# A change to a kernel

A Trainium2 kernel in raw Bass. Each change is traced through the code before it is run; then its result is given, and at the end why.

## The inputs

From the reference program:

~~~python
kernel_name = 'mk_flamingo_gated_d4_seqx_r8_20a6da'
~~~

The reference program's inputs, by name, type and shape:

~~~text
x: float32 [4, 256, 256]
ctx_1024: float32 [4, 256, 128]
fside_BxS2xS2_0: float32 [4, 256, 256]
g_xattn: float32 [4]
g_ffn: float32 [4]
L0_xattn_Wq: float32 [128, 128]
L0_xattn_bq: float32 [128]
L0_xattn_Wk: float32 [128, 128]
L0_xattn_bk: float32 [128]
L0_ffn_gate_W_packed: int32 [2048, 128]
L0_ffn_gate_scales: float32 [2048, 8]
L0_ffn_up_W_packed: int32 [2048, 128]
L0_ffn_up_scales: float32 [2048, 8]
L0_ffn_down_W_packed: int32 [256, 1024]
L0_ffn_down_scales: float32 [256, 64]
L1_ffn_Wr: float32 [16, 256]
L1_ffn_bias: float32 [16]
L1_ffn_Wg: float32 [16, 256, 128]
L1_ffn_Wu: float32 [16, 256, 128]
L1_ffn_Wd: float32 [16, 128, 256]
L1_ffn_sWg: float32 [256, 128]
L1_ffn_sWu: float32 [256, 128]
L1_ffn_sWd: float32 [128, 256]
L2_xattn_Wq: float32 [256, 256]
L2_xattn_bq: float32 [256]
L2_xattn_Wk: float32 [128, 256]
L2_xattn_bk: float32 [256]
L2_xattn_Wv: float32 [128, 256]
L2_xattn_bv: float32 [256]
L2_xattn_Wkv_dca: float32 [128, 512]
L2_xattn_bkv_dca: float32 [512]
L2_xattn_qn_w: float32 [16]
L2_xattn_qn_b: float32 [16]
L2_xattn_kn_w: float32 [16]
L2_xattn_kn_b: float32 [16]
L2_xattn_kn_dca_w: float32 [16]
L2_xattn_kn_dca_b: float32 [16]
L2_xattn_Wo: float32 [256, 256]
L2_xattn_bo: float32 [256]
L2_ffn_ln_w: float32 [256]
L2_ffn_ln_b: float32 [256]
L2_ffn_W1: float32 [1024, 256]
L2_ffn_b1: float32 [1024]
L2_ffn_W2: float32 [256, 1024]
L2_ffn_b2: float32 [256]
L3_xattn_in_proj_w: float32 [256, 128]
L3_xattn_conv_w: float32 [256, 1, 4]
L3_xattn_conv_b: float32 [256]
L3_xattn_x_proj_w: float32 [40, 256]
L3_xattn_dt_proj_w: float32 [256, 8]
L3_xattn_dt_proj_b: float32 [256]
L3_xattn_A_log: float32 [256, 16]
L3_xattn_D: float32 [256]
L3_ffn_gate_w: float32 [8, 256]
L3_ffn_gate_proj: float32 [8, 176, 256]
L3_ffn_up_proj: float32 [8, 176, 256]
L3_ffn_down_proj: float32 [8, 256, 176]
~~~

## The kernel

This version passes the check below. Parts that the changes do not touch are left out, as marked.

~~~python
from contextlib import ExitStack
import concourse.bass as bass
from concourse import mybir
P = 128
B, S, D, C = 4, 256, 256, 128
T = B * S
NT = T // P
KD = D // P
HALF = T // 2
TPH = HALF // P
LN_EPS = 1e-5
ROUND = 12582912.0
# ... lines 13 to 18 left out
U32 = mybir.dt.uint32
I32 = mybir.dt.int32
# ... lines 21 to 23 left out
class Steps:
    def __init__(self, eng, sem):
        self.eng, self.sem, self.n = eng, sem, 0
    def mark(self, ins):
        ins.then_inc(self.sem, 1)
        self.n += 1
    def settle(self):
        self.eng.wait_ge(self.sem, self.n)
    def link(self, ins):
        self.mark(ins)
        self.settle()
def build(nc, a, out):
    with ExitStack() as ctx:
        def sb(name, shape, dt=F32):
            return ctx.enter_context(nc.sbuf_tensor(name, shape, dt))
        s_out = ctx.enter_context(nc.semaphore("out_stored"))
        held = []
        def sem(name):
            held.append(nc.alloc_semaphore(name=name))
            return held[-1]
        def give_back():
            with nc.Block(f"give_back_{len(held)}") as block:
                @block.gpsimd
                def _(pool):
                    nc.clear_and_free_semaphores(held)
            held.clear()
        ps = ctx.enter_context(nc.psum_tensor("ps", [P, 8, 512], F32))
        psb = ps[:, :, :].rearrange("p b n -> p (b n)").bitcast(BF16).rearrange("p (b n) -> p b n", b=8)
        x = sb("x", [P, NT, D])
        h = sb("h", [P, NT, D])
        hT = sb("hT", [P, KD, T])
        ctxT = sb("ctxT", [P, T])
        yssm = sb("yssm", [P, KD, T])
        ident = sb("ident", [P, P])
        identb = sb("identb", [P, P], BF16)
        iota = sb("iota", [P, P])
        pcol = sb("pcol", [P, 1])
        cnt1 = sb("cnt1", [P, P])
        tri, ones = sb("tri", [P, P], BF16), sb("ones", [P, P], BF16)
        tg = sb("tg", [P, 8])
        lnst = sb("lnst", [P, NT, 6])
        lnmv = sb("lnmv", [P, NT, 2])
        lnsd = sb("lnsd", [P, 2, NT])
        W1q = sb("W1q", [P, KD, 4 * D], BF16)
        W2q = sb("W2q", [P, 4 * D // P, D], BF16)
        regA = sb("regA", [P, 12288])
# ... lines 70 to 76 stand in the diff
        regB = low.enter_context(nc.sbuf_tensor("regB", [P, WORDS_B], F32))
        high = ExitStack()
        regC = high.enter_context(nc.sbuf_tensor("regC", [P, WORDS_C], F32, side="right"))
        class Arena:
            def __init__(self, *regs):
                self.regs = [[r, 0, r.shape[1]] for r in regs]
            def take(self, shape, dt=F32):
                n = 1
                for s in shape:
                    n *= s
                words = n if dt in (F32, I32, U32) else (n + 1) // 2
                words = (words + 7) // 8 * 8
                for r in self.regs:
                    if r[1] + words <= r[2]:
                        v = r[0][:, r[1]:r[1] + (n if dt in (F32, I32, U32) else n // 2)]
                        r[1] += words
                        break
                else:
                    raise ValueError(f"arena full for {shape}: {[(q[1], q[2]) for q in self.regs]}")
                if dt != F32:
                    v = v.bitcast(dt)
                if len(shape) > 1:
                    names = "abcde"[:len(shape)]
                    v = v.rearrange(f"p ({' '.join(names)}) -> p {' '.join(names)}",
                                    **{k: s for k, s in zip(names[1:], shape[1:])})
                return v
        def count_up(dve, v):
            v.link(nc.vector.memset(cnt1[:, :], 1.0))
            v.link(nc.vector.tensor_tensor_scan(iota[:, :], cnt1[:, :], cnt1[:, :], -1.0, ALU.mult, ALU.add))
            v.link(nc.vector.tensor_tensor(cnt1[:, :], ident[:, :], iota[:, :], ALU.mult))
            v.link(nc.vector.tensor_reduce(pcol[:, :], cnt1[:, :], AX.X, ALU.add))
        def norm_on_vector(dve, v, s_var, s_sd, s_h, interleave=False, src=x, dst=h):
            for t in range(NT):
                v.mark(nc.vector.bn_stats(lnst[:, t, :], src[:, t, :]))
            v.settle()
            for t in range(NT):
                v.mark(nc.vector.bn_aggr(lnmv[:, t, :], lnst[:, t, :]))
            v.settle()
# ... lines 115 to 143 left out
        raw = [regB[:, i * 2048:(i + 1) * 2048].bitcast(I32) for i in range(3)]
# ... lines 145 to 152 left out
        def dequant_on_vector(dve, v, dq, s_pk, pieces):
            code, sign = dq
            for n in pieces:
# ... lines 156 to 158 left out
                v.mark(nc.vector.tensor_scalar(code, lo16, 9 - 4 * par, 0x0E00,
                                               ALU.logical_shift_left, ALU.bitwise_and))
                v.link(nc.vector.tensor_scalar(sign, lo16, 12 - 4 * par, 0x8000,
                                               ALU.logical_shift_left, ALU.bitwise_and))
# ... lines 163 to 171 left out
        def stage0():
# ... lines 173 to 179 left out
            s_c, s_x, s_in = sem("s0_context"), sem("s0_x"), sem("s0_constants")
            s_var, s_sd, s_h = sem("s0_var"), sem("s0_sd"), sem("s0_h")
            s_proj, s_qk, s_en, s_mx = sem("s0_proj"), sem("s0_qk"), sem("s0_en"), sem("s0_mx")
            s_exp, s_att, s_hTp, s_hT = sem("s0_exp"), sem("s0_att"), sem("s0_hTp"), sem("s0_hT")
            s_pk = [sem(f"s0_pk{i}") for i in range(3)]
            s_aTp, s_aT, s_mix, s_v = sem("s0_aTp"), sem("s0_aT"), sem("s0_mix"), sem("s0_v")
            s_tg = sem("s0_gates")
# ... lines 187 to 282 left out
        def stage1():
# ... lines 284 to 303 left out
            s_var, s_sd, s_h, s_hTp, s_hT = (sem("s1_" + n) for n in ("var", "sd", "h", "hTp", "hT"))
            s_gu, s_gel, s_itm, s_down, s_add, s_v = (sem("s1_" + n) for n in ("gu", "gel", "itm", "down", "add", "v"))
            s_b, s_c, s_bu, s_dA, s_ready, s_scan, s_hc, s_y = (
                sem("s1_" + n) for n in ("brow", "crow", "bu", "dA", "ready", "scan", "hc", "y"))
            s_w, s_xi, s_xc, s_u, s_z, s_xp, s_bcs, s_pre, s_e, s_dt, s_max, s_A, s_skip = (
                sem("m_" + n) for n in "w xi xc u z xp bcs pre e dt max A skip".split())
# ... lines 310 to 320 left out
            with nc.Block("stage1") as block:
# ... lines 322 to 372 left out
                def _(pe):
                    def row(g, j):
# ... lines 375 to 380 left out
                        nc.tensor.matmul(ps[:, 6 + j, :], selb[0:3 * NBC, r:r + 1].broadcast_to([3 * NBC, P]),
# ... lines 382 to 452 left out
                def _(dve):
                    v = Steps(dve, s_v)
                    norm_on_vector(dve, v, s_var, s_sd, s_h, interleave=True)
                    def convolve(k):
# ... lines 457 to 460 left out
                        for q in range(TAPS - 1):
                            ins = nc.vector.scalar_tensor_tensor(o, xpad[:, k, :, q:q + S], cw[:, k, q:q + 1], o,
# ... lines 463 to 467 left out
                    def split_rows_1():
                        dve.wait_ge(s_xp, 1)
                        v.mark(nc.vector.tensor_copy(dtl[R:R + DTR, :], pair[R:R + DTR, :]))
# ... lines 471 to 473 left out
                    def split_rows_2():
                        v.link(nc.vector.tensor_tensor(bcf[0:R, :], bcf[0:R, :], bc2[0:R, :], ALU.subtract))
                        v.mark(nc.vector.tensor_copy(bcs[0:NBC, :], bc1[0:NBC, :]))
                        v.mark(nc.vector.tensor_copy(bcs[NBC:2 * NBC, :], bc2[NBC:2 * NBC, :]))
                        v.mark(nc.vector.tensor_copy(bcs[2 * NBC:R, :], bcf[2 * NBC:R, :]))
                        v.settle()
# ... lines 480 to 497 left out
                    v.mark(nc.vector.memset(xpad[:, :, :, 0:TAPS - 1], 0.0))
# ... lines 499 to 502 left out
                    def add_half(hf):
                        dve.wait_ge(s_down, NHC * (hf + 1))
                        for i in range(2):
                            xv = x[:, hf * TPH + 2 * i:hf * TPH + 2 * i + 2, :]
                            ins = nc.vector.scalar_tensor_tensor(xv, ps[:, i, :].rearrange("p (t n) -> p t n", t=2),
                                                                 tg[:, 4:5], xv, ALU.mult, ALU.add)
                        ins.then_inc(s_add, 1)
                    def scan_group(g):
                        hf, n = divmod(g, NST)
                        dve.wait_ge(s_b, g + 1)
                        for k in range(KD):
                            v.mark(nc.vector.tensor_tensor(dBu[:, k, :], half(du, k, hf), ps[:, 6, :], ALU.mult))
                        v.settle()
                        dve.sem_inc(s_bu, 1)
                        dve.wait_ge(s_dA, KD * (g + 1))
                        for k in range(KD):
                            v.mark(nc.vector.tensor_tensor_scan(hs[:, k, :], dA[:, g % RD, k].rearrange("p b l -> p (b l)"),
                                                                dBu[:, k, :], 0.0, ALU.mult, ALU.add))
                        v.settle()
# ... lines 522 to 525 left out
                        for k in range(KD):
                            ins = nc.vector.tensor_tensor(hc[:, g % 2, k, :], hs[:, k, :], ps[:, 7, :], ALU.mult)
# ... lines 528 to 574 left out
        def stage2():
# ... lines 576 to 594 left out
            (s_var, s_sd, s_h, s_hTp, s_hT, s_fs, s_v, s_am, s_s, s_xs, s_xsP, s_q, s_qP, s_qT, s_mm, s_rowP, s_row,
             s_gus, s_sil, s_am2, s_s2, s_as, s_asP, s_q2, s_q2P, s_q2T, s_mm2, s_row2P, s_row2, s_tokx, s_tokw, s_rec, s_sc) = (
                sem("s2_" + n) for n in ("var sd h hTp hT fs v am s xs xsP q qP qT mm rowP row gus sil am2 s2 as asP q2 "
# ... lines 598 to 604 left out
            with nc.Block("stage2") as block:
# ... lines 606 to 644 left out
                def _(pe):
# ... lines 646 to 656 left out
                    for j in range(2):
                        pe.wait_ge(s_q, j + 1)
                        turn_on_tensor(pe, qb[:, j], 4 * j, None, None, s_qP, dst_psum=psb, idn=identb)
                        if j == 0:
                            pe.wait_ge(s_tokx, 1)
                            pe.wait_ge(s_qT, 4)
                            for t in range(NT):
                                m = nc.tensor.matmul(ps[:, t // 4, (t % 4) * P:(t % 4 + 1) * P],
                                                     tok[:, 0, 1, t:t + 1].broadcast_to([P, P]), ident[:, :],
# ... lines 666 to 683 left out
                    for j in range(2):
                        if j == 1:
                            pe.wait_ge(s_tokw, 1)
                            for t in range(NT):
                                m = nc.tensor.matmul(ps[:, 6 + t // 4, (t % 4) * P:(t % 4 + 1) * P],
                                                     tok2[:, 1, 1, t:t + 1].broadcast_to([P, P]), ident[:, :],
# ... lines 690 to 703 left out
                def _(dve):
# ... lines 705 to 719 left out
                    def round_rows(r, src, tk, q, qb_, s_done):
                        dve.wait_ge(s_rec, r + 1)
                        for t in range(NT // 2):
                            v.mark(nc.vector.tensor_scalar(q[:, t, :], src[:, t, :], tk[:, 2, t:t + 1], None, ALU.mult))
                        v.settle()
# ... lines 725 to 729 left out
                    v.mark(nc.vector.tensor_reduce(am[:, 1, :], segs(fsT), AX.X, ALU.max, apply_absolute_value=True))
# ... lines 731 to 734 left out
                    nc.vector.tensor_tensor(segs(xs), segs(hT[:, :, :]), am[:, 0, :].unsqueeze(2).broadcast_to([P, NT, S]),
                                            ALU.mult).then_inc(s_xs, 1)
                    nc.vector.tensor_tensor(segs(ws), segs(fsT), am[:, 2, :].unsqueeze(2).broadcast_to([P, NT, S]),
# ... lines 738 to 744 left out
                    for b in range(B):
                        dve.wait_ge(s_mm, b + 1)
                        for o in range(2):
                            v.mark(nc.vector.scalar_tensor_tensor(
                                gu[:, b, o, :], ps[:, b, o * S:(o + 1) * S], tok[:, 1, 1, 2 * b + o:2 * b + o + 1],
                                rows[:, 0, b * S:(b + 1) * S], ALU.mult, ALU.mult))
                    v.settle()
                    v.link(nc.vector.tensor_reduce(am2[:, 1, :], tiles(ctxT[:, :], S), AX.X, ALU.max,
                                                   apply_absolute_value=True))
                    v.settle()
# ... lines 755 to 759 left out
                    nc.vector.tensor_tensor(tiles(as2, S), tiles(aT, S), am2[:, 0, :].unsqueeze(2).broadcast_to([P, B, S]),
                                            ALU.mult).then_inc(s_as, 1)
                    nc.vector.tensor_tensor(tiles(wd2, S), tiles(ctxT[:, :], S),
                                            am2[:, 2, :].unsqueeze(2).broadcast_to([P, B, S]), ALU.mult).then_inc(s_as, 1)
# ... lines 764 to 769 left out
                    for b in range(B):
                        dve.wait_ge(s_mm2, b + 1)
                        for o in range(2):
                            t = 2 * b + o
                            v.mark(nc.vector.scalar_tensor_tensor(
                                res[:, t * D:(t + 1) * D], ps[:, b, o * D:(o + 1) * D], tok2[:, 0, 1, t:t + 1],
                                rows[:, 1, b * S:(b + 1) * S], ALU.mult, ALU.mult))
                        v.settle()
# ... lines 778 to 780 left out
        def stage6():
            ar = Arena(regC)
            sil, gated = ar.take([NT, D]), ar.take([NT, D])
            s_var, s_sd, s_h, s_sil, s_gt, s_gP, s_v = (sem("s6_" + n) for n in ("var sd h sil gt gP v").split())
# ... lines 785 to 840 left out
        def mx_scales(v, src, am):
            n = src.shape[1]
            v.link(nc.vector.tensor_reduce(am[:, 0, 0:n], src, AX.X, ALU.max, apply_absolute_value=True))
            e = am[:, 0, 0:n].bitcast(I32)
            v.link(nc.vector.tensor_scalar(e, e, 0x7F800000, None, ALU.bitwise_and))
            v.mark(nc.vector.tensor_scalar(am[:, 1, 0:n], am[:, 0, 0:n], 2.0 ** -100, ROUND / 64, ALU.max, ALU.mult))
            v.link(nc.vector.tensor_scalar(am[:, 2, 0:n], am[:, 0, 0:n], 2.0 ** -100, 127 / 64, ALU.max, ALU.mult))
        def mx_wide(am, c, n):
            return am[:, c, 0:n].unsqueeze(2).broadcast_to([P, n, BLK])
        def mx_wide(am, c, n):
            return am[:, c, 0:n].unsqueeze(2).broadcast_to([P, n, BLK])
# ... lines 852 to 894 left out
        def moe_stage(tag, E, NC, W, router, gate_col, s_weights, loads, ar, parts, sel_name,
# ... lines 896 to 901 left out
            top, idx, idf, wk = ar.take([NT, 8]), ar.take([NT, 8], U32), ar.take([NT, 2]), ar.take([NT, 2])
# ... lines 903 to 905 left out
            if with_w5:
                raw5, wq5, tmp5, am5 = ar.take([2, KD * FF]), ar.take([2, KD * FF], BF16), ar.take([QW]), ar.take([3, QW // BLK])
                s_wq, s_wqT = sem(f"{tag}_wq"), sem(f"{tag}_wqT")
            (s_var, s_sd, s_h, s_hTp, s_hT, s_v, s_lg, s_ein, s_exp, s_comb, s_cTp, s_cT, s_gu, s_gel, s_itm, s_down,
             s_add, s_tw, s_hL, s_wH, s_wL, s_sl, s_sel, s_zero) = (sem(f"{tag}_" + n) for n in (
# ... lines 911 to 915 left out
            over = lambda v: v.unsqueeze(2).broadcast_to([P, NT, E])
            with nc.Block(tag) as block:
# ... lines 918 to 972 left out
                def _(pe):
# ... lines 974 to 996 left out
                    def token_weights(u):
                        hf, c = divmod(u, NC)
                        if routed(u):
                            rows = (selS[0:KC, c:c + 1].broadcast_to([KC, P]) if shared
# ... lines 1001 to 1033 left out
                def _(dve):
# ... lines 1035 to 1047 left out
                    if shared:
                        v.link(nc.vector.tensor_tensor(lg, psl, bias[:, :].unsqueeze(1).broadcast_to([P, NT, E]), ALU.add))
# ... lines 1050 to 1057 left out
                    for t in range(NT):
                        v.mark(nc.vector.max(top[:, t, :], lg[:, t, :]))
                    v.settle()
                    for t in range(NT):
                        v.mark(nc.vector.max_index(idx[:, t, :], top[:, t, :], lg[:, t, :]))
                    v.settle()
                    v.link(nc.vector.tensor_copy(idf, idx[:, :, 0:2]))
                    if shared:
# ... lines 1066 to 1068 left out
                        v.link(nc.vector.tensor_tensor(wk, top[:, :, 0:2], col[:, 1, :].unsqueeze(2).broadcast_to([P, NT, 2]),
# ... lines 1070 to 1076 left out
                    it = iota[:, 0:E].unsqueeze(1).broadcast_to([P, NT, E])
                    for k, dst in ((0, comb), (1, hit)):
                        v.link(nc.vector.tensor_tensor(dst, it, over(idf[:, :, k]), ALU.is_equal))
# ... lines 1080 to 1085 left out
                    def add_half(hf):
                        dve.wait_ge(s_down, NC * (hf + 1))
                        for i in range(2):
                            xv = x[:, hf * TPH + 2 * i:hf * TPH + 2 * i + 2, :]
                            ins = nc.vector.scalar_tensor_tensor(xv, ps[:, i, :].rearrange("p (t n) -> p t n", t=2),
# ... lines 1091 to 1097 left out
                        v.link(nc.vector.tensor_tensor(o, gel[:, u % 2, :], ps[:, 3 + 2 * (u % 2), :], ALU.mult))
                        if routed(u):
                            dve.wait_ge(s_tw, sum(routed(w) for w in range(u + 1)))
                            v.link(nc.vector.tensor_tensor(o, o, ps[:, 6 + u % 2, :], ALU.mult))
                        v.link(nc.vector.tensor_copy(iP[HI][:, u % 2, :], o))
                        nc.vector.tensor_tensor(iP[LO][:, u % 2, :], o, iP[HI][:, u % 2, :].bitcast(F32),
                                                ALU.subtract).then_inc(s_itm, 1)
                        if u == NC:
                            add_half(0)
                        if with_w5:
                            quantize_w5(dve, v, u, raw5, wq5, tmp5, am5, s_wq)
                    add_half(1)
        def sparse_moe(tag, E, F, NB, W, WE, router, gate_col, s_weights, loads, ar, shared=False, bias=None,
                       with_w5=False, store=False):
            FT = -(-F // P)
            fsize = [min(P, F - i * P) for i in range(FT)]
            GU = 2 * F
            DOWN = KD * GU
            NG, NY = 4, 4
            NR = 2 * NT
            lg, ex = ar.take([NT, E]), ar.take([NT, E])
            top, idx, idf, wk = ar.take([NT, 8]), ar.take([NT, 8], U32), ar.take([NT, 2]), ar.take([NT, 2])
            col = ar.take([3, NT])
            oh = ar.take([2, NT, E])
            both = ar.take([NT, E], BF16)
            unit = ar.take([E])
            cnti, nbi = ar.take([E], I32), ar.take([E], I32)
            nbf, ends, starts = ar.take([E]), ar.take([E]), ar.take([E])
            base = ar.take([NT, E])
            picked = ar.take([2, NT, E])
            slotf, rowf, blkf = ar.take([2, NT]), ar.take([2, NT]), ar.take([2, NT])
            sloti, blki = ar.take([2, NT], I32), ar.take([2, NT], I32)
            ohr = ar.take([NR, P], BF16)
# ... lines 1131 to 1137 stand in the diff
            xT = ar.take([2, KD, P])
            sil, itm = ar.take([2, F]), ar.take([2, F])
            iT = ar.take([2, FT, P])
            yo = ar.take([NY, D])
            yk = ar.take([2, NT, D])
            if with_w5:
                raw5, wq5, tmp5, am5 = ar.take([2, KD * FF]), ar.take([2, KD * FF], BF16), ar.take([QW]), ar.take([3, QW // BLK])
                s_wq, s_wqT = sem(f"{tag}_wq"), sem(f"{tag}_wqT")
            NS = NT if shared else 0
            (s_var, s_sd, s_h, s_hTp, s_hT, s_v, s_lg, s_ein, s_exp, s_hrow, s_unit, s_both, s_rank, s_tokr, s_ohr, s_inv, s_eb, s_rid,
             s_xTp, s_xT, s_gu, s_sil, s_itm, s_iTp, s_iT, s_y, s_yo, s_x) = (sem(f"{tag}_" + n) for n in (
                 "var sd h hTp hT v lg ein exp hrow unit both rank tokr ohr inv eb rid "
# ... lines 1150 to 1156 stand in the diff
                @block.sync
                def _(sp):
                    if with_w5:
                        load_w5(sp, raw5)
                    for i in range(2):
# ... lines 1162 to 1170 stand in the diff
                            sp.dma_start(xrows[:, hf * TPH:(hf + 1) * TPH, :],
                                         x[:, hf * TPH:(hf + 1) * TPH, :]).then_inc(s_out, 16)
                        sp.wait_ge(s_out, 32)
                @block.gpsimd
# ... lines 1175 to 1192 stand in the diff
                def _(act):
                    norm_on_scalar(act, s_var, s_sd)
                    for i in range(NT // 2):
                        act.wait_ge(s_hTp, i + 1)
                        nc.scalar.copy(hT[:, :, i * 2 * P:(i + 1) * 2 * P], turned(2 + i)).then_inc(s_hT, 1)
                    act.wait_ge(s_ein, 1)
                    if shared:
                        nc.scalar.activation(ex, lg, ACT.Exp).then_inc(s_exp, 1)
                    else:
                        nc.scalar.activation(col[:, 1, :], col[:, 0, :], ACT.Exp).then_inc(s_exp, 1)
                    def keep_x(u):
                        act.wait_ge(s_xTp, u + 1)
                        if u >= 2:
                            act.wait_ge(s_gu, u - 1)
                        nc.scalar.copy(xT[:, u % 2].rearrange("p k n -> p (k n)"),
                                       ps[:, block_banks(u)[0], 0:KD * P]).then_inc(s_xT, 1)
                    def silu(u):
                        act.wait_ge(s_gu, u + 1)
                        if u >= 2:
                            act.wait_ge(s_itm, u - 1)
                        nc.scalar.activation(sil[:, u % 2, :], ps[:, block_banks(u)[1], 0:F], ACT.Silu).then_inc(s_sil, 1)
                    for i in range(NB + 1):
                        if i < NB:
                            keep_x(i)
                        if i >= 1:
                            silu(i - 1)
                    for u in range(NB, NB + NS):
                        silu(u)
                    if with_w5:
                        keep_w5(act, s_wqT)
                @block.tensor
                def _(pe):
                    turn_on_tensor(pe, h, 2, s_h, lambda t: t + 1, s_hTp)
# ... lines 1226 to 1249 left out
                    def turn_rows(u):
                        pe.wait_ge(s_got[u % NG], 16 * (u // NG + 1))
                        if u >= 2:
                            pe.wait_ge(s_xT, u - 1)
                        for k in range(KD):
                            m = nc.tensor.transpose(ps[:, block_banks(u)[0], k * P:(k + 1) * P], xg[:, u % NG, k * P:(k + 1) * P],
                                                    ident[:, :])
                        m.then_inc(s_xTp, 1)
                    def gate_up(u, at):
                        if u < NB:
# ... lines 1260 to 1262 left out
                        for k in range(KD):
                            lhs = xT[:, u % 2, k, :] if u < NB else hT[:, k, (u - NB) * P:(u - NB + 1) * P]
                            m = nc.tensor.matmul(ps[:, block_banks(u)[1], 0:GU], lhs, W[:, bass.ds(at + k * GU, GU)],
# ... lines 1266 to 1271 left out
                        for i, n in enumerate(fsize):
                            m = nc.tensor.transpose(ps[0:n, block_banks(u)[2], i * P:(i + 1) * P], itm[:, u % 2, i * P:i * P + n],
                                                    ident[:, :])
                        m.then_inc(s_iTp, 1)
                    def down(u, at):
                        pe.wait_ge(s_iT, FT * (u + 1))
                        if 2 <= u < NB:
                            pe.wait_ge(s_yo, u - 1)
                        elif u >= NB + 2:
                            pe.wait_ge(s_x, u - NB - 1)
                        elif u >= NB:
                            pe.wait_ge(s_xT, NB)
                        for i, n in enumerate(fsize):
                            m = nc.tensor.matmul(ps[:, block_banks(u)[3], 0:D], iT[0:n, u % 2, i, :],
                                                 W[0:n, bass.ds(at + DOWN + i * D, D)], start=i == 0, stop=i == FT - 1)
                        m.then_inc(s_y, 1)
                    at = {}
                    for i in range(NB + NS + 3):
                        if i < NB:
                            at[i] = nc.tensor.value_load(ebi[0:1, i:i + 1], min_val=0, max_val=(E - 1) * WE)
                            turn_rows(i)
                        elif i < NB + NS:
                            at[i] = E * WE
                        if 1 <= i <= NB + NS:
                            gate_up(i - 1, at[i - 1])
                        if 2 <= i <= NB + NS + 1:
                            turn_hidden(i - 2)
                        if i >= 3:
                            down(i - 3, at[i - 3])
                    if with_w5:
                        turn_w5(pe, wq5, s_wq, s_wqT)
                @block.vector
                def _(dve):
                    v = Steps(dve, s_v)
                    norm_on_vector(dve, v, s_var, s_sd, s_h)
                    nc.vector.tensor_scalar(tri[:, :], iota[:, :], pcol[:, 0:1], None, ALU.is_gt).then_inc(s_unit, 1)
                    nc.vector.memset(ones[:, :], 1.0).then_inc(s_unit, 1)
                    nc.vector.memset(unit, 1.0).then_inc(s_unit, 1)
                    dve.wait_ge(s_lg, 1)
                    psl = ps[:, 6, 0:NT * E].rearrange("p (t e) -> p t e", e=E)
                    if shared:
                        v.link(nc.vector.tensor_tensor(lg, psl, bias[:, :].unsqueeze(1).broadcast_to([P, NT, E]), ALU.add))
                        v.link(nc.vector.tensor_reduce(col[:, 0, :], lg, AX.X, ALU.max))
                        nc.vector.tensor_tensor(lg, lg, over(col[:, 0, :]), ALU.subtract).then_inc(s_ein, 1)
                        dve.wait_ge(s_exp, 1)
                        v.link(nc.vector.tensor_reduce(col[:, 1, :], ex, AX.X, ALU.add))
                        v.link(nc.vector.reciprocal(col[:, 2, :], col[:, 1, :]))
                        v.link(nc.vector.tensor_tensor(lg, ex, over(col[:, 2, :]), ALU.mult))
                    else:
                        v.link(nc.vector.tensor_copy(lg, psl))
                    for t in range(NT):
                        v.mark(nc.vector.max(top[:, t, :], lg[:, t, :]))
                    v.settle()
                    for t in range(NT):
                        v.mark(nc.vector.max_index(idx[:, t, :], top[:, t, :], lg[:, t, :]))
                    v.settle()
                    v.link(nc.vector.tensor_copy(idf, idx[:, :, 0:2]))
                    it = iota[:, 0:E].unsqueeze(1).broadcast_to([P, NT, E])
                    for k in range(2):
                        v.mark(nc.vector.tensor_tensor(oh[:, k], it, over(idf[:, :, k]), ALU.is_equal))
                    v.settle()
                    nc.vector.tensor_tensor(both, oh[:, 0], oh[:, 1], ALU.add).then_inc(s_both, 1)
                    if shared:
                        v.link(nc.vector.tensor_reduce(col[:, 0, :], top[:, :, 0:2], AX.X, ALU.add))
                        v.link(nc.vector.tensor_scalar(col[:, 0, :], col[:, 0, :], 1e-9, None, ALU.add))
                        v.link(nc.vector.reciprocal(col[:, 1, :], col[:, 0, :]))
                        v.link(nc.vector.tensor_tensor(wk, top[:, :, 0:2], col[:, 1, :].unsqueeze(2).broadcast_to([P, NT, 2]),
                                                       ALU.mult))
                    else:
                        nc.vector.tensor_tensor(col[:, 0, :], top[:, :, 1], top[:, :, 0], ALU.subtract).then_inc(s_ein, 1)
                        dve.wait_ge(s_exp, 1)
                        v.link(nc.vector.tensor_scalar(col[:, 2, :], col[:, 1, :], 1.0, None, ALU.add))
                        v.link(nc.vector.reciprocal(wk[:, :, 0], col[:, 2, :]))
                        v.link(nc.vector.tensor_tensor(wk[:, :, 1], wk[:, :, 0], col[:, 1, :], ALU.mult))
                    v.link(nc.vector.tensor_scalar(wk, wk, tg[:, gate_col:gate_col + 1], None, ALU.mult))
                    dve.wait_ge(s_rank, 1)
                    v.link(nc.vector.tensor_scalar(cnti, ps[:, 6, 0:E], float(P - 1), None, ALU.add))
                    v.link(nc.vector.tensor_scalar(nbi, cnti, 7, None, ALU.logical_shift_right))
                    v.link(nc.vector.tensor_copy(nbf, nbi))
                    dve.wait_ge(s_unit, 3)
                    v.link(nc.vector.tensor_tensor_scan(ends, unit, nbf, 0.0, ALU.mult, ALU.add))
                    v.link(nc.vector.tensor_tensor(starts, ends, nbf, ALU.subtract))
                    v.link(nc.vector.scalar_tensor_tensor(base, starts.unsqueeze(1).broadcast_to([P, NT, E]), float(P),
                                                          ps[:, 7, 0:NT * E].rearrange("p (t e) -> p t e", e=E),
                                                          ALU.mult, ALU.add))
                    for k in range(2):
                        v.mark(nc.vector.tensor_tensor(picked[:, k], oh[:, k], base, ALU.mult))
                    v.settle()
                    flat2 = lambda w: w.rearrange("p k t -> p (k t)")
                    v.link(nc.vector.tensor_reduce(flat2(slotf), picked.rearrange("p k t e -> p (k t) e"), AX.X, ALU.add))
                    v.link(nc.vector.tensor_copy(sloti, slotf))
                    v.link(nc.vector.tensor_scalar(blki, sloti, 7, None, ALU.logical_shift_right))
                    v.link(nc.vector.tensor_copy(blkf, blki))
                    v.link(nc.vector.scalar_tensor_tensor(rowf, blkf, -float(P), slotf, ALU.mult, ALU.add))
                    v.link(nc.vector.tensor_tensor(ohb, iota[:, 0:32].unsqueeze(1).broadcast_to([P, NR, 32]),
                                                   flat2(blkf).unsqueeze(2).broadcast_to([P, NR, 32]), ALU.is_equal))
                    nc.vector.tensor_scalar(tokr[:, :, 0, :], ohb, pcol[:, 0:1], None, ALU.mult).then_inc(s_tokr, 1)
# ... lines 1369 to 1375 stand in the diff
                                                rowf[:, k].unsqueeze(2).broadcast_to([P, NT, P]),
                                                ALU.is_equal).then_inc(s_ohr, 1)
                    v.link(nc.vector.tensor_tensor(le, ends.unsqueeze(1).broadcast_to([P, 32, E]),
                                                   iota[:, 0:32].unsqueeze(2).broadcast_to([P, 32, E]), ALU.is_le))
# ... lines 1380 to 1387 stand in the diff
                            dve.wait_ge(s_iTp, u - 1)
                        nc.vector.tensor_tensor(itm[:, u % 2, :], sil[:, u % 2, :], ps[:, block_banks(u)[1], F:GU],
                                                ALU.mult).then_inc(s_itm, 1)
                    def keep_hidden(u):
                        dve.wait_ge(s_iTp, u + 1)
                        if u >= 2:
                            dve.wait_ge(s_y, u - 1)
                        for i, n in enumerate(fsize):
                            nc.vector.tensor_copy(iT[0:n, u % 2, i, :],
                                                  ps[0:n, block_banks(u)[2], i * P:(i + 1) * P]).then_inc(s_iT, 1)
                    def keep_rows(u):
                        dve.wait_ge(s_y, u + 1)
                        if u >= NY:
                            dve.wait_ge(s_st[u % NY], 16 * (u // NY))
                        nc.vector.tensor_copy(yo[:, u % NY, :], ps[:, block_banks(u)[3], 0:D]).then_inc(s_yo, 1)
                    def add_shared(u):
                        t = u - NB
                        dve.wait_ge(s_y, u + 1)
                        nc.vector.scalar_tensor_tensor(x[:, t, :], ps[:, block_banks(u)[3], 0:D], tg[:, gate_col:gate_col + 1],
                                                       x[:, t, :], ALU.mult, ALU.add).then_inc(s_x, 1)
                    for i in range(1, NB + NS + 3):
                        if i <= NB + NS:
                            gated(i - 1)
                        if 2 <= i <= NB + NS + 1:
                            keep_hidden(i - 2)
                        if i >= 3:
                            if i - 3 < NB:
                                keep_rows(i - 3)
                            else:
                                add_shared(i - 3)
# ... lines 1418 to 1424 stand in the diff
                                                              ALU.mult, ALU.add))
                        nc.vector.scalar_tensor_tensor(x[:, t, :], yk[:, 1, t, :], wk[:, t, 1:2], x[:, t, :],
                                                       ALU.mult, ALU.add).then_inc(s_x, 1)
        def stage3():
            sparse_moe("stage3", NE3, P, NB3, W3, UW3, rt3, 5, s_w3, 7, Arena(regA, regC), shared=True, bias=bias3,
                       with_w5=True)
        NH, HD, NDCA = 16, 16, 16
        HPAD = 2 * HD
        SCALE4, EPS4 = HD ** -0.5, 1e-6
        NMAIN = S - NDCA
        VW = 2 * (HD + 1)
        HC, KS, KA = 64, 3 * HD, 3 * HD + 4
        HPB = P // HC
        NBLK = NH // HPB
        def stage4(k4T, q4T, regD):
            ar = Arena(regA, regD, regC)
            qpad, kpad = ar.take([2, 2, NH, HC]), ar.take([2, 2, NH, HC])
            kv = ar.take([NT, 2 * D])
            q = ar.take([NT, D])
            NG = 2 * NH
            sq = ar.take([2, NG * HD])
            vaug = ar.take([NT, NH, VW])
            prob = ar.take([4, 2 * S])
            wq, wkv, wdca, wo = ar.take([KD, D]), ar.take([2 * D]), ar.take([2 * D]), ar.take([KD, D])
            ctxm, ctxd = ar.take([B, P]), ar.take([B, P])
            bkv = ar.take([2, 2 * D])
            bq, bo = ar.take([D]), ar.take([D])
            qn, kn = ar.take([2, HD]), ar.take([2, 2, HD])
            mask = ar.take([2, 2])
            st = ar.take([3, 2, NG])
            dev = ar.take([B, 2, NG])
            rz = ar.take([8])
            pvT = ar.take([2, 2 * S])
# ... lines 1458 to 1460 left out
            (s_var, s_sd, s_h, s_hTp, s_hT, s_wk, s_w, s_v, s_q, s_qe, s_kv, s_kve, s_kb, s_qv, s_qs, s_sqi, s_sq, s_kp, s_qp, s_T, s_Te,
             s_s1, s_mx, s_qm, s_s2, s_p, s_pv, s_pe, s_pt, s_o, s_oP, s_oT, s_fin, s_ctx, s_va) = (
                sem("s4_" + n) for n in ("var sd h hTp hT wk w v q qe kv kve kb qv qs sqi sq kp qp T Te s1 mx qm s2 p pv pe pt o oP oT "
# ... lines 1464 to 1466 left out
            wide = lambda c: c.unsqueeze(2).broadcast_to([P, NG, HD])
# ... lines 1468 to 1472 left out
            with nc.Block("stage4") as block:
# ... lines 1474 to 1491 left out
                def _(pool):
# ... lines 1493 to 1506 left out
                    for par in range(2):
                        for j in range(2):
                            c0 = j * (HD + 1) + HD
                            ones = kpad[:, 0, par, :, KS + j].unsqueeze(1).broadcast_to([P, NT // 2, NH])
                            nc.gpsimd.tensor_copy(vaug[:, par::2, :, c0], ones).then_inc(s_va, 1)
                    def add_biases(b):
# ... lines 1513 to 1516 left out
                        nc.gpsimd.tensor_tensor(q[:, 2 * b:2 * b + 2, :], q[:, 2 * b:2 * b + 2, :],
                                                bq.unsqueeze(1).broadcast_to([P, 2, D]), ALU.add).then_inc(s_kb, 1)
# ... lines 1519 to 1535 left out
                def _(act):
# ... lines 1537 to 1543 left out
                    def squares(b):
                        act.wait_ge(s_sqi, 2 * b + 2)
                        for i, src in enumerate((kview, groups(q))):
                            nc.scalar.activation(sq[:, i, :].rearrange("p (g d) -> p g d", d=HD),
                                                 src[:, NG * b:NG * (b + 1), :], ACT.Square).then_inc(s_sq, 1)
# ... lines 1549 to 1721 left out
                def _(dve):
# ... lines 1723 to 1726 left out
                    def both(b):
                        return [(i, src[:, NG * b:NG * (b + 1), :]) for i, src in enumerate((kview, groups(q)))]
                    def center_heads(b):
# ... lines 1730 to 1732 left out
                        for i, src in both(b):
                            v.mark(nc.vector.tensor_reduce(st[:, 1, i, :], src, AX.X, ALU.add))
                        v.settle()
# ... lines 1736 to 1745 left out
                    def scale_heads(b):
# ... lines 1747 to 1749 left out
                        for i, src in both(b):
                            v.mark(nc.vector.tensor_tensor(src, src, wide(dev[:, b, i, :]), ALU.mult))
                        v.settle()
                    def affine_heads(b):
                        keys = kv[:, 2 * b:2 * b + 2, :].rearrange("p t (g d) -> p t g d", d=HPAD)[:, :, :, 0:HD]
                        queries = both(b)[1][1]
                        for row, op in ((0, ALU.mult), (1, ALU.add)):
                            v.mark(nc.vector.tensor_tensor(keys, keys, kn[:, :, row, :].unsqueeze(2)
                                                           .broadcast_to([P, 2, NH, HD]), op))
                            v.mark(nc.vector.tensor_tensor(queries, queries, qn[:, row, :].unsqueeze(1)
                                                           .broadcast_to([P, NG, HD]), op))
                            v.settle()
                    def pads(b, which):
                        for src, pad, lo, his, s_done in (
# ... lines 1764 to 1766 left out
                            for c0 in his:
                                v.mark(nc.vector.tensor_copy(dst[:, :, c0:c0 + HD], sv))
                            v.settle()
# ... lines 1770 to 1786 left out
                    def normalize(j):
# ... lines 1788 to 1791 left out
                        v.link(nc.vector.tensor_tensor(part, pv[:, :, 0:HD], rz.unsqueeze(2).broadcast_to([P, 8, HD]),
# ... lines 1793 to 1825 left out
                    for i in range(4):
                        dve.wait_ge(s_fin, i + 1)
                        xb = x[:, 2 * i:2 * i + 2, :]
                        v.link(nc.vector.tensor_tensor(q[:, 2 * i:2 * i + 2, :], ps[:, 4 + i, :].rearrange("p (t n) -> p t n", t=2),
                                                       bo.unsqueeze(1).broadcast_to([P, 2, D]), ALU.add))
                        nc.vector.scalar_tensor_tensor(xb, q[:, 2 * i:2 * i + 2, :], tg[:, 2:3], xb, ALU.mult, ALU.add)
        def stage5():
# ... lines 1833 to 1845 left out
            (s_var, s_sd, s_h, s_var2, s_sd2, s_h2, s_b, s_v, s_hw, s_hb, s_ra, s_rs, s_q1, s_q1P, s_q1T, s_y1, s_y1b,
             s_g1, s_q2, s_q2P, s_q2T, s_y2, s_x) = (
                sem("s5_" + n) for n in ("var sd h var2 sd2 h2 b v hw hb ra rs q1 q1P q1T y1 y1b g1 q2 q2P q2T y2 x").split())
            with nc.Block("stage5") as block:
# ... lines 1850 to 1855 left out
                def _(pool):
                    hbv = hb.rearrange("p (i n) -> p i n", n=2 * D)
                    row = lambda w: w.unsqueeze(1).broadcast_to([P, 2, D])
# ... lines 1859 to 1997 left out
def kernel(**inputs):
# ... lines 1999 to 2014 left out
    arrays = {
# ... lines 2016 to 2055 left out
        "iota": np.arange(16, dtype=np.float32),
# ... lines 2057 to 2061 left out
    args = {k: nc.dram_tensor("in_" + k, v.shape, _mybir.dt.from_np(v.dtype), kind="ExternalInput").ap()
            for k, v in arrays.items()}
    out = nc.dram_tensor("out_x", (B, S, D), F32, kind="ExternalOutput").ap()
# ... lines 2065 to 2067 left out
~~~

## The check

Each version is built for the chip and then run in the instruction-level simulator with its race detector on. The run must end, and the outputs must be finite and agree with the reference within bounds. A version can fail by a data race, a semaphore race, a deadlock, NaN or inf, wrong values, a read of memory that it has not written, or a refusal by the build. The simulator fills memory that was never written with NaN and refuses most reads of bytes that still belong to an earlier tile.

## Change 1, to the kernel above

~~~diff
--- before.py
+++ after.py
@@ -70,7 +70,7 @@
         g8 = sb("g8", [P, 8])
         rt3, rt7 = sb("rt3", [P, KD, 16]), sb("rt7", [P, KD, 8])
         h_rows = nc.dram_tensor("h_rows", (T, D), F32).ap()
-        y_rows = nc.dram_tensor("y_rows", (31 * P, D), F32).ap()
+        y_rows = nc.dram_tensor("y_rows", (P + 2 * T, D), F32).ap()
         bias3 = sb("bias3", [P, 16])
         WORDS_B = WORDS_C = 13056
         low = ExitStack()
@@ -1131,7 +1131,8 @@
             ohb = ar.take([NR, 32])
             tokr = ar.take([NR, 2, 32], BF16)
             low_id = ar.take([32])
-            rowid = ar.take([32], U32)
+            rowid, outid = ar.take([32], U32), ar.take([32], U32)
+            slot_f, slot_i, unused = ar.take([32]), ar.take([32], I32), ar.take([32])
             le = ar.take([32, E])
             eb, ebi = ar.take([32]), ar.take([32], I32)
             xg = ar.take([NG, D])
@@ -1150,7 +1151,7 @@
                  "xTp xT gu sil itm iTp iT y yo x").split())
             s_got = [sem(f"{tag}_got{i}") for i in range(NG)]
             s_st = [sem(f"{tag}_stored{i}") for i in range(NY)]
-            s_yk = [sem(f"{tag}_yk{i}") for i in range(NT)]
+            s_yk = [sem(f"{tag}_yk{i}") for i in range(NT // 2)]
             over = lambda v: v.unsqueeze(2).broadcast_to([P, NT, E])
             xrows = out.rearrange("b (h p) d -> p (b h) d", p=P)
             with nc.Block(tag) as block:
@@ -1162,9 +1163,13 @@
                         sp.wait_ge(s_h, NT // 2 * (i + 1))
                         sp.dma_start(h_rows.rearrange("(t p) d -> p t d", p=P)[:, i * NT // 2:(i + 1) * NT // 2, :],
                                      h[:, i * NT // 2:(i + 1) * NT // 2, :]).then_inc(s_hrow, 16)
-                    for b in range(NB):
-                        sp.wait_ge(s_yo, b + 1)
-                        sp.dma_start(y_rows[b * P:(b + 1) * P, :], yo[:, b % NY, :]).then_inc(s_st[b % NY], 16)
+                    for j in range(NY):
+                        sp.wait_ge(s_st[j], 16 * len(range(j, NB, NY)))
+                    for i in range(NT // 2):
+                        for k in range(2):
+                            r = P + k * T + 2 * i * P
+                            sp.dma_start(yk[:, k, 2 * i:2 * i + 2, :],
+                                         y_rows[r:r + 2 * P, :].rearrange("(t p) d -> p t d", p=P)).then_inc(s_yk[i], 16)
                     if store:
                         for hf in range(2):
                             sp.wait_ge(s_x, NS + TPH * (hf + 1))
@@ -1175,18 +1180,19 @@
                 def _(pool):
                     pool.wait_ge(s_hrow, 32)
                     pool.wait_ge(s_rid, 1)
-                    for b in range(NB):
-                        if b >= NG:
-                            pool.wait_ge(s_xTp, b - NG + 1)
-                        nc.gpsimd.indirect_dma_start(xg[:, b % NG, :], None, h_rows,
-                                                     bass.IndirectOffsetOnAxis(rowid[:, b:b + 1], 0)).then_inc(s_got[b % NG], 16)
-                    for j in range(NY):
-                        pool.wait_ge(s_st[j], 16 * len(range(j, NB, NY)))
-                    for t in range(NT):
-                        for k in range(2):
-                            nc.gpsimd.indirect_dma_start(yk[:, k, t, :], None, y_rows[0:NB * P, :],
-                                                         bass.IndirectOffsetOnAxis(sloti[:, k, t:t + 1].bitcast(U32), 0)
-                                                         ).then_inc(s_yk[t], 16)
+                    LAG = 2 * NG
+                    for i in range(NB + LAG):
+                        if i < NB:
+                            if i >= NG:
+                                pool.wait_ge(s_xTp, i - NG + 1)
+                            nc.gpsimd.indirect_dma_start(xg[:, i % NG, :], None, h_rows,
+                                                         bass.IndirectOffsetOnAxis(rowid[:, i:i + 1], 0)
+                                                         ).then_inc(s_got[i % NG], 16)
+                        if i >= LAG:
+                            b = i - LAG
+                            pool.wait_ge(s_yo, b + 1)
+                            nc.gpsimd.indirect_dma_start(y_rows, bass.IndirectOffsetOnAxis(outid[:, b:b + 1], 0),
+                                                         yo[:, b % NY, :], None).then_inc(s_st[b % NY], 16)
                 def block_banks(u):
                     return u % 2, 2 + u % 2, 4 + u % 2, (6 if u < NB else 0) + u % 2
                 @block.scalar
@@ -1369,7 +1375,8 @@
                     for k in range(2):
                         o = slice(k * NT, (k + 1) * NT)
                         ins = nc.vector.tensor_tensor(tokr[:, o, 1, :], ohb[:, o, :],
-                                                      iota[:, 0:NT].unsqueeze(2).broadcast_to([P, NT, 32]), ALU.mult)
+                                                      iota[:, 1 + k * NT:1 + (k + 1) * NT].unsqueeze(2)
+                                                      .broadcast_to([P, NT, 32]), ALU.mult)
                     ins.then_inc(s_tokr, 1)
                     for k in range(2):
                         nc.vector.tensor_tensor(ohr[:, k * NT:(k + 1) * NT, :], iota[:, :].unsqueeze(1).broadcast_to([P, NT, P]),
@@ -1380,8 +1387,13 @@
                     v.link(nc.vector.tensor_reduce(eb, le, AX.X, ALU.add))
                     nc.vector.tensor_scalar(ebi, eb, float(E - 1), float(WE), ALU.min, ALU.mult).then_inc(s_eb, 1)
                     dve.wait_ge(s_inv, 1)
-                    v.link(nc.vector.tensor_copy(low_id, ps[:, 6, 0:32]))
-                    nc.vector.scalar_tensor_tensor(rowid, ps[:, 6, 32:64], float(P), low_id, ALU.mult, ALU.add).then_inc(s_rid, 1)
+                    v.link(nc.vector.tensor_scalar(unused, ps[:, 6, 32:64], 0.0, pcol[:, 0:1], ALU.is_equal, ALU.mult))
+                    v.link(nc.vector.tensor_tensor(low_id, ps[:, 6, 0:32], unused, ALU.add))
+                    v.link(nc.vector.scalar_tensor_tensor(slot_f, ps[:, 6, 32:64], float(P), low_id, ALU.mult, ALU.add))
+                    v.link(nc.vector.tensor_scalar(slot_i, slot_f, float(T - P), None, ALU.add))
+                    v.mark(nc.vector.tensor_copy(outid, slot_f))
+                    nc.vector.tensor_scalar(rowid.bitcast(I32), slot_i, T - 1, None, ALU.bitwise_and).then_inc(s_rid, 1)
+                    v.settle()
                     def gated(u):
                         dve.wait_ge(s_sil, u + 1)
                         if u >= 2:
@@ -1418,7 +1430,7 @@
                         if with_w5:
                             quantize_w5(dve, v, i, raw5, wq5, tmp5, am5, s_wq)
                     for t in range(NT):
-                        dve.wait_ge(s_yk[t], 32)
+                        dve.wait_ge(s_yk[t // 2], 32)
                         if shared:
                             dve.wait_ge(s_x, t + 1)
                         v.link(nc.vector.scalar_tensor_tensor(x[:, t, :], yk[:, 0, t, :], wk[:, t, 0:1], x[:, t, :],
~~~

### Trace

1. The hunks, in order.
 - `y_rows` goes from 31*P = 3968 rows to P + 2*T = 2176 rows (DRAM).
 - The arena gains `outid`, `slot_f`, `slot_i` and `unused`, 32 words each.
 - `s_yk` shrinks from 8 to 4 semaphores.
 - SP loses the block stores. It now waits on `s_st` and loads `yk` with 8 plain DMAs.
 - Pool keeps the `xg` gathers, loses the `yk` gathers and gains scatters `yo` -> `y_rows` by `outid`, with LAG = 8.
 - `tokr[:, o, 1, :]` now takes iota columns 1 + k*NT onward.
 - DVE builds `unused`, `low_id`, `slot_f`, `slot_i`, `outid` and `rowid` from PSUM bank 6.
 - The final DVE wait is `s_yk[t // 2]` >= 32.

2. Space. The growth is 4*32 words = 512 bytes per partition in `Arena(regA, regC)`. The sizes of `FF` and `QW` are left out, so the total cannot be formed. The growth is small. `y_rows` shrinks; the old slice `y_rows[0:NB*P]` is gone with the gathers that used it.

3. Are the ids right? `count_up` scans from -1.0 adding 1, so `iota[j]` = j. For k=0 the columns 1..8 hold 1..8; for k=1 they hold 9..16. All are exact in BF16, as is `pcol` up to 127. A used slot therefore has high = 1 + 8k + t and low = p, so `slot_f` = 128 + 1024k + 128t + p, between 128 and 2175. The table has 2176 rows, so this is in bounds. An unused slot has high = 0 and low = 0, `unused` = 1*pcol, and so `slot_f` = p, between 0 and 127.

4. `rowid`: `slot_i` = slot_f + 896. Used: 1024(k+1) + 128t + p, and `& 1023` leaves 128t + p, the token row of `h_rows` in "(t p)" order. Unused: 896 + p, a valid written row. The bitwise operation has integer input and integer output, as in the existing `e` mask. Values stay far below 2^24. The ids close.

5. Operands. `tensor_scalar(unused, ps[:, 6, 32:64], 0.0, pcol[:, 0:1], ...)` mixes an immediate with a [P,1] pointer, both fp32; the Trainium skill's scalar-operand page allows both kinds. It has one PSUM tensor input, as does the `low_id` add and the `slot_f` operation. Outputs are in SBUF. No Pool instruction touches PSUM; `outid` and `yo` are SBUF.

6. Same-engine hazards on DVE. `unused`, `low_id`, `slot_f` and `slot_i` are each closed by `v.link`. `outid` is only marked, and `s_rid` is raised by the `rowid` instruction. Could Pool read `outid` early? The first scatter is at i = 8 behind `pool.wait_ge(s_yo, 1)`. `keep_rows(0)` comes after DVE's `v.settle()`, which has waited for the `outid` mark. The chain outid -> settle -> s_yo -> Pool closes it. `rowid` is covered by `s_rid`.

7. Could bank 6 be overwritten while these longer reads run? `down(0)` writes bank 6 for an even block. It needs `xg` 0, whose gather waits for `s_rid`, raised after all linked PSUM reads. Closed.

8. Deadlock? Pool trips:
 - i=0..3 gather with no `s_xTp` wait; i=4..7 wait for `s_xTp` >= 1..4.
 - i=8: `s_xTp` >= 5, gather 8, then `s_yo` >= 1, scatter 0.
 - `keep_rows(4)` waits for `s_st[0]` >= 16, which is scatter 0 at i=8. That needs turn_rows(4), which is PE iteration 4, before down(4) at iteration 7. Satisfied.
 - Middle: `keep_rows(15)` needs scatter 11 at i=19, whose gather 19 needs turn_rows(15). `down(15)` sits three PE iterations after that. Satisfied.
 - Last, with NB=31 as the old table size suggests: i=31..38 only scatter blocks 23..30, waiting on `s_yo` up to 31. `keep_rows(30)` needs scatter 26 at i=34, which needs only `s_yo` >= 27. Satisfied.
 No cycle.

9. Semaphore counts. `s_st[j]` gets 16 per scatter, and DVE admits block u only after u-4 has landed, so one scatter at a time is in flight per semaphore. SP waits for 16*len(range(j, 31, 4)) = 128, 128, 128, 112, which are the full totals. `s_yk[i]` gets 16 from k=0 and 16 from k=1; DVE waits for 32, the full sum. Closed.

10. `yk` contents: row r = 128 + 1024k + 256i, split "(t p)", lands at `yk[:, k, 2i:2i+2]`, matching step 3. Each (token, k) owns one slot, so all rows 128..2175 are written. The SP reads follow all four `s_st` totals. Rows 0..127 are never read. Values and initialisation close.

11. Within one scatter, are destination rows distinct? Used rows are unique, and unused rows are p, one per partition. This respects the rule that indices be unique within one DMA.

12. Across scatters, do two blocks with an unused slot on the same partition write the same row p? Yes: the unused row does not depend on b. Blocks offer 31*128 = 3968 slots, and 2*T = 2048 are used, leaving 1920 unused. Spread over 128 rows that is 15 writers per row on average, so some row has at least 15 writers among 31 blocks. Blocks spaced at least 4 apart could number at most 8. Some pair at distance 1 to 3 therefore shares a row whatever the routing. Trailing blocks beyond the last used one share all 128 rows.

13. Is such a pair ordered? Scatter b is followed on Pool by gather b+9 and scatter b+1. The waits between are `s_xTp` and `pool.wait_ge(s_yo, b + 2)`. `keep_rows(b+1)` waits only for `s_st[(b+1) % 4]` >= 16*((b+1)//4), which is scatter b-3. The PE chain behind `s_xTp` reaches `s_yo` of older blocks, thus scatters no newer than that. Nothing waits for scatter b before scatter b+1, b+2 or b+3. Only b+4 is ordered.

14. Does the queue order them? Both are issued from GpSimd. The Trainium skill's DMA page, "Two DMAs through the same engine are not ordered", states that placement on one queue is no substitute for a wait on the completion semaphore. So two writes to `y_rows[p]` in DRAM are unordered. The old code wrote disjoint slices `y_rows[b * P:(b + 1) * P, :]`, so the overlap is new. If a detector takes the whole `y_rows` operand as the footprint, every neighbouring pair overlaps too. The junk rows are never read, so values are unharmed and only a race report results.

15. Weighing. Ids, bounds, counts, liveness and the later reads all close. The one fault is the write-write overlap on rows 0..127 between scatters at distance 1 to 3, present for any routing. It is met when the second scatter is issued, before the `yk` loads. A pass would need the detector to count same-queue DMA writes as ordered or not to follow the indirect destination. The forecast is a data race in DRAM.

Verdict before the run: it fails with a data race (chance of passing: 36 in 100).

### Result

The version failed with a data race.

~~~text
RaceCondition: Single-core race (core 0)
WRITE(y_rows) without proper synchronization with prior op WRITE(y_rows) that updates stage3_stored1 to 16, but this WRITE only waited on stage3_stored1 >= 0. Both are SDMA packets (numbered per (queue, engine) ring, over the whole run, in the order their producers registered them): prior is packet #43 on SWDGE queue 0 (qPoolDynamic) engine 0; current is packet #47 on SWDGE queue 0 (qPoolDynamic) engine 0: same ring (engine 0), but no packet from #43 up to (not including) #47 carries DMB or WB, and a bit on the later packet itself orders nothing before it. Remedy: DMB or WB on the earlier pack [cut]
Prior Instruction I-2396 :  PL DMACopy out=[dt.float32@y_rows_set:[[256, 2176], [1, 256]]] in=[dt.float32@regA_set+6696:[[12288, 128], [1, 256]], dt.uint32@regA_set+3433:[[12288, 128], [1, 1]], R[Pool_last_index_2394]] queue=qPoolDynamic mode=Copy oob_is_err=True cce_op=AluOpType.bypass single_packet=False ant_dge_precooked=False  update:S[stage3_stored1]+=16
Current Instruction I-2412 :  PL DMACopy out=[dt.float32@y_rows_set:[[256, 2176], [1, 256]]] in=[dt.float32@regA_set+7208:[[12288, 128], [1, 256]], dt.uint32@regA_set+3435:[[12288, 128], [1, 1]], R[Pool_last_index_2410]] queue=qPoolDynamic mode=Copy oob_is_err=True cce_op=AluOpType.bypass single_packet=False ant_dge_precooked=False  update:S[stage3_stored3]+=16
~~~

## Why change 1 failed

Another version passed the same check. Against the failing version:

~~~diff
--- before.py
+++ after.py
@@ -70,7 +70,7 @@
         g8 = sb("g8", [P, 8])
         rt3, rt7 = sb("rt3", [P, KD, 16]), sb("rt7", [P, KD, 8])
         h_rows = nc.dram_tensor("h_rows", (T, D), F32).ap()
-        y_rows = nc.dram_tensor("y_rows", (P + 2 * T, D), F32).ap()
+        y_rows = nc.dram_tensor("y_rows", (31 * P + 2 * T, D), F32).ap()
         bias3 = sb("bias3", [P, 16])
         WORDS_B = WORDS_C = 13056
         low = ExitStack()
@@ -1132,7 +1132,7 @@
             tokr = ar.take([NR, 2, 32], BF16)
             low_id = ar.take([32])
             rowid, outid = ar.take([32], U32), ar.take([32], U32)
-            slot_f, slot_i, unused = ar.take([32]), ar.take([32], I32), ar.take([32])
+            slot_f, slot_i, unused, spare = ar.take([32]), ar.take([32], I32), ar.take([32]), ar.take([32])
             le = ar.take([32, E])
             eb, ebi = ar.take([32]), ar.take([32], I32)
             xg = ar.take([NG, D])
@@ -1167,7 +1167,7 @@
                         sp.wait_ge(s_st[j], 16 * len(range(j, NB, NY)))
                     for i in range(NT // 2):
                         for k in range(2):
-                            r = P + k * T + 2 * i * P
+                            r = NB * P + k * T + 2 * i * P
                             sp.dma_start(yk[:, k, 2 * i:2 * i + 2, :],
                                          y_rows[r:r + 2 * P, :].rearrange("(t p) d -> p t d", p=P)).then_inc(s_yk[i], 16)
                     if store:
@@ -1311,6 +1311,7 @@
                     v = Steps(dve, s_v)
                     norm_on_vector(dve, v, s_var, s_sd, s_h)
                     nc.vector.tensor_scalar(tri[:, :], iota[:, :], pcol[:, 0:1], None, ALU.is_gt).then_inc(s_unit, 1)
+                    v.link(nc.vector.tensor_scalar(spare, iota[:, 0:32], float(P), pcol[:, 0:1], ALU.mult, ALU.add))
                     nc.vector.memset(ones[:, :], 1.0).then_inc(s_unit, 1)
                     nc.vector.memset(unit, 1.0).then_inc(s_unit, 1)
                     dve.wait_ge(s_lg, 1)
@@ -1375,7 +1376,7 @@
                     for k in range(2):
                         o = slice(k * NT, (k + 1) * NT)
                         ins = nc.vector.tensor_tensor(tokr[:, o, 1, :], ohb[:, o, :],
-                                                      iota[:, 1 + k * NT:1 + (k + 1) * NT].unsqueeze(2)
+                                                      iota[:, NB + k * NT:NB + (k + 1) * NT].unsqueeze(2)
                                                       .broadcast_to([P, NT, 32]), ALU.mult)
                     ins.then_inc(s_tokr, 1)
                     for k in range(2):
@@ -1387,10 +1388,10 @@
                     v.link(nc.vector.tensor_reduce(eb, le, AX.X, ALU.add))
                     nc.vector.tensor_scalar(ebi, eb, float(E - 1), float(WE), ALU.min, ALU.mult).then_inc(s_eb, 1)
                     dve.wait_ge(s_inv, 1)
-                    v.link(nc.vector.tensor_scalar(unused, ps[:, 6, 32:64], 0.0, pcol[:, 0:1], ALU.is_equal, ALU.mult))
+                    v.link(nc.vector.scalar_tensor_tensor(unused, ps[:, 6, 32:64], 0.0, spare, ALU.is_equal, ALU.mult))
                     v.link(nc.vector.tensor_tensor(low_id, ps[:, 6, 0:32], unused, ALU.add))
                     v.link(nc.vector.scalar_tensor_tensor(slot_f, ps[:, 6, 32:64], float(P), low_id, ALU.mult, ALU.add))
-                    v.link(nc.vector.tensor_scalar(slot_i, slot_f, float(T - P), None, ALU.add))
+                    v.link(nc.vector.tensor_scalar(slot_i, slot_f, float(-NB * P % T), None, ALU.add))
                     v.mark(nc.vector.tensor_copy(outid, slot_f))
                     nc.vector.tensor_scalar(rowid.bitcast(I32), slot_i, T - 1, None, ALU.bitwise_and).then_inc(s_rid, 1)
                     v.settle()
~~~

The deciding rule comes from the message and a skill page: two DMA writes to the same bytes need a completion wait between them. The DMA page says the same queue or engine does not order them.

`unused` is `is_equal` times `pcol[:, 0:1]`, without the block number. Every empty slot on partition p gets `outid` = p, so blocks share `y_rows` rows 0 to 127.

The message names the pair. `stage3_stored1` reaching 16 is the scatter of block 1, and `stage3_stored3` marks block 3. The `yo` offsets 6696 and 7208 differ by two slots, and the ids lie at 3433 and 3435. `pool.wait_ge(s_yo, b + 1)` for block 3 leads only to `keep_rows(3)`, which first waits on `s_st` for block 4. Nothing waits for block 1.

The repair builds `spare` = 128*j + p and multiplies by it. Block j's empty slots own rows 128*j + p, below 3968. Used slots move up to 3968..6015 through the `NB + k * NT` columns, the 6016-row tensor, `r` and `float(-NB * P % T)`. That cures the overlap: the scatters stay unordered but touch distinct rows.

On a chip the output is unharmed. Used rows are unique, and the `yk` loads begin at row 128, so the contested rows are never read. Only the checker objects (chip not run).

The trace in hindsight. Steps 12 to 14 decided it: 3968 - 2048 = 1920 empty slots over 128 rows gives 15 writers per row on average, so at least 15 on some row, while 31 blocks hold at most 8 spaced four apart, so an unordered pair must share a row. The reported pair, blocks 1 and 3, is at distance 2, inside the predicted 1 to 3. Step 8 took NB = 31 from the old table size; the repaired `31 * P + 2 * T` beside `r = NB * P + ...` agrees. Step 2 formed no space total because sizes are left out, and the build went through. The doubts of steps 14 and 15 are settled: same-queue writes are not taken as ordered, and the rows of an indirect destination are likely followed, since the passing version keeps equally unordered scatters into one tensor.

To carry over. When plain stores to disjoint slices become indirect scatters, work out the row index of the padding slots for each block. Two scatters that can be in flight together must not share even a dump row that nobody reads, unless a completion wait separates them.
